# Degree-histogram batches on the vector engine: a small PSUM clear added in the key bank

A Trainium2 kernel in raw Bass, reviewed for correctness before it was run.

## The reference

~~~python
import numpy as np
import jax
import jax.numpy as jnp
def _softmax(x, axis=-1):
    return jax.nn.softmax(x, axis=axis)
def _gelu(x):
    return jax.nn.gelu(x, approximate=True)
def _silu(x):
    return jax.nn.silu(x)
def _sigmoid(x):
    return jax.nn.sigmoid(x)
def _layernorm(x, axis=-1, eps=1e-05):
    m = jnp.mean(x, axis=axis, keepdims=True)
    v = jnp.var(x, axis=axis, keepdims=True)
    return (x - m) / jnp.sqrt(v + eps)
def _scatter_add(tgt, idx, src, axis=0):
    return tgt.at[idx].add(src)
def _segment_sum(src, seg, n):
    return jax.ops.segment_sum(src, seg, n)
kernel_name = 'mk_gnn_preln_d2_gnn_r8_0a64fb'
def setup_inputs(seed: int=0):
    np.random.seed(seed)
    _w = jnp.asarray
    def _rec_inputs():
        import jax
        import jax.numpy as jnp
        _gk = jax.random.key(seed)
        x = -0.0005121 + 1.001 * jax.random.normal(jax.random.fold_in(_gk, 1), (12500, 32), jnp.float32)
        _s = jax.random.randint(jax.random.fold_in(_gk, 2), (100000,), 0, 12500, jnp.int32)
        _d = jax.random.randint(jax.random.fold_in(_gk, 3), (100000,), 0, 12500, jnp.int32)
        _loop = jnp.arange(12500, dtype=jnp.int32)
        src = jnp.concatenate([_s, _d, _loop])
        dst = jnp.concatenate([_d, _s, _loop])
        _o = jnp.argsort(dst, stable=True)
        src = src[_o]
        dst = dst[_o]
        edge_attr_32 = 0.000216709 + 1.00012 * jax.random.normal(jax.random.fold_in(_gk, 12), (212500, 32), jnp.float32)
        edge_attr_4 = 0.000714719 + 1.00021 * jax.random.normal(jax.random.fold_in(_gk, 13), (212500, 4), jnp.float32)
        return (x, src, dst, edge_attr_32, edge_attr_4)
    x, src, dst, edge_attr_32, edge_attr_4 = _rec_inputs()
    def _L0_gnn_setup():
        import jax, jax.numpy as jnp
        import numpy as np
        N_NODES = 12500
        key = jax.random.key(seed)
        k1, k2, k3, k4 = jax.random.split(key, 4)
        features = jax.random.normal(k1, (N_NODES, 32), dtype=jnp.float32)
        src = jax.random.randint(k2, (200000,), 0, N_NODES, dtype=jnp.int64)
        dst = jax.random.randint(k3, (200000,), 0, N_NODES, dtype=jnp.int64)
        weight = jax.random.normal(k4, (32, 32), dtype=jnp.float32) * (1.0 / np.sqrt(32.0))
        bias = jnp.zeros((32,), dtype=jnp.float32)
        return {'features': features, 'src': src, 'dst': dst, 'weight': weight, 'bias': bias}
    _L0_gnn_all = _L0_gnn_setup()
    _L0_gnn_in = {k: v for k, v in _L0_gnn_all.items() if k in ('weight', 'bias')}
    del _L0_gnn_all
    def _L1_gnn_setup():
        import jax, jax.numpy as jnp
        import numpy as np
        MUL = 8
        N_NODES = 12500
        N_EDGES = 100000
        EDGE_DIM = 32
        MLP_DIM = 64
        W_NUMEL = 4 * MUL * MUL
        ALPHA = 0.25
        C110 = 1.0 / np.sqrt(3.0)
        SI_SCALE = 1.0 / np.sqrt(MUL)
        key = jax.random.key(seed)
        ks = jax.random.split(key, 10)
        node_attr = jax.random.normal(ks[0], (N_NODES, 4 * MUL), dtype=jnp.float32)
        edge_index = jax.random.randint(ks[1], (2, N_EDGES), 0, N_NODES, dtype=jnp.int64)
        edge_sh = jax.random.normal(ks[2], (N_EDGES, 4), dtype=jnp.float32)
        edge_feat = jax.random.normal(ks[3], (N_EDGES, EDGE_DIM), dtype=jnp.float32)
        W1 = jax.random.normal(ks[4], (EDGE_DIM, MLP_DIM), dtype=jnp.float32) / np.sqrt(EDGE_DIM)
        b1 = jnp.zeros((MLP_DIM,), dtype=jnp.float32)
        W2 = jax.random.normal(ks[5], (MLP_DIM, W_NUMEL), dtype=jnp.float32) / np.sqrt(MLP_DIM)
        b2 = jnp.zeros((W_NUMEL,), dtype=jnp.float32)
        si_w0 = jax.random.normal(ks[6], (MUL, MUL), dtype=jnp.float32)
        si_w1 = jax.random.normal(ks[7], (MUL, MUL), dtype=jnp.float32)
        return {'node_attr': node_attr, 'edge_index': edge_index, 'edge_sh': edge_sh, 'edge_feat': edge_feat, 'W1': W1, 'b1': b1, 'W2': W2, 'b2': b2, 'si_w0': si_w0, 'si_w1': si_w1}
    _L1_gnn_all = _L1_gnn_setup()
    _L1_gnn_in = {k: v for k, v in _L1_gnn_all.items() if k in ('W1', 'b1', 'W2', 'b2', 'si_w0', 'si_w1')}
    del _L1_gnn_all
    return {'x': x, 'src': src, 'dst': dst, 'edge_attr_32': edge_attr_32, 'edge_attr_4': edge_attr_4, 'L0_gnn_weight': _L0_gnn_in['weight'], 'L0_gnn_bias': _L0_gnn_in['bias'], 'L1_gnn_W1': _L1_gnn_in['W1'], 'L1_gnn_b1': _L1_gnn_in['b1'], 'L1_gnn_W2': _L1_gnn_in['W2'], 'L1_gnn_b2': _L1_gnn_in['b2'], 'L1_gnn_si_w0': _L1_gnn_in['si_w0'], 'L1_gnn_si_w1': _L1_gnn_in['si_w1']}
def reference(x, src, dst, edge_attr_32, edge_attr_4, L0_gnn_weight, L0_gnn_bias, L1_gnn_W1, L1_gnn_b1, L1_gnn_W2, L1_gnn_b2, L1_gnn_si_w0, L1_gnn_si_w1):
    import jax
    import jax.numpy as jnp
    def _L0_gnn_ref(features, src, dst, weight, bias):
        import jax, jax.numpy as jnp
        import numpy as np
        N_NODES = 12500
        n = features.shape[0]
        ones = jnp.ones(src.shape[0], dtype=features.dtype)
        deg_out = jax.ops.segment_sum(ones, src, num_segments=n)
        deg_in = jax.ops.segment_sum(ones, dst, num_segments=n)
        norm_src = jax.lax.rsqrt(jnp.maximum(deg_out, 1.0))
        norm_dst = jax.lax.rsqrt(jnp.maximum(deg_in, 1.0))
        h = features * norm_src[:, None]
        msgs = h[src]
        agg = jax.ops.segment_sum(msgs, dst, num_segments=n)
        agg = agg * norm_dst[:, None]
        out = agg @ weight + bias
        return jax.nn.relu(out)
    def _L1_gnn_ref(node_attr, edge_index, edge_sh, edge_feat, W1, b1, W2, b2, si_w0, si_w1):
        import jax, jax.numpy as jnp
        import numpy as np
        MUL = 8
        N_NODES = 12500
        N_EDGES = 100000
        EDGE_DIM = 32
        MLP_DIM = 64
        W_NUMEL = 4 * MUL * MUL
        ALPHA = 0.25
        C110 = 1.0 / np.sqrt(3.0)
        SI_SCALE = 1.0 / np.sqrt(MUL)
        n = node_attr.shape[0]
        e = edge_sh.shape[0]
        h = jax.nn.relu(edge_feat @ W1 + b1)
        w = (h @ W2 + b2).reshape(e, 4, MUL, MUL)
        w_000, w_011, w_101, w_110 = (w[:, 0], w[:, 1], w[:, 2], w[:, 3])
        s = node_attr[:, :MUL]
        v = node_attr[:, MUL:].reshape(n, MUL, 3)
        src, dst = (edge_index[0], edge_index[1])
        s_e = s[src]
        v_e = v[src]
        sh0 = edge_sh[:, 0]
        sh1 = edge_sh[:, 1:4]
        m0 = ALPHA * (jnp.einsum('ei,eio->eo', s_e * sh0[:, None], w_000) + C110 * jnp.einsum('eim,em,eio->eo', v_e, sh1, w_110))
        m1 = ALPHA * (jnp.einsum('ei,em,eio->eom', s_e, sh1, w_011) + jnp.einsum('eim,eio->eom', v_e * sh0[:, None, None], w_101))
        out0 = jax.ops.segment_sum(m0, dst, num_segments=n)
        out1 = jax.ops.segment_sum(m1.reshape(e, MUL * 3), dst, num_segments=n).reshape(n, MUL, 3)
        out0 = out0 + SI_SCALE * (s @ si_w0)
        out1 = out1 + SI_SCALE * jnp.einsum('nim,io->nom', v, si_w1)
        return jnp.concatenate([out0, out1.reshape(n, MUL * 3)], axis=-1)
    edge_index = jnp.stack([src, dst])
    h = jnp.maximum(_layernorm(x, axis=-1), 0.0)
    x = x + _L0_gnn_ref(h, src, dst, L0_gnn_weight, L0_gnn_bias)
    h = jnp.maximum(_layernorm(x, axis=-1), 0.0)
    x = x + _L1_gnn_ref(h, edge_index, edge_attr_4, edge_attr_32, L1_gnn_W1, L1_gnn_b1, L1_gnn_W2, L1_gnn_b2, L1_gnn_si_w0, L1_gnn_si_w1)
    return x
_drawn_inputs = setup_inputs
def setup_inputs(seed=0):
    import zlib
    import numpy as np
    out = dict(_drawn_inputs(seed))
    spreads = {'L0_gnn_bias': (0.0, 0.1), 'L1_gnn_b1': (0.0, 0.1), 'L1_gnn_b2': (0.0, 0.1)}
    factors = {}
    for name, (base, spread) in spreads.items():
        noise = np.random.default_rng([zlib.crc32(name.encode()), seed]).standard_normal(out[name].shape)
        drawn = base * np.exp(spread * noise) if base else spread * noise
        out[name] = jnp.asarray(drawn.astype(out[name].dtype))
    for name, factor in factors.items():
        out[name] = (out[name] * factor).astype(out[name].dtype)
    return out
~~~

## The kernel before

This version passed the check below.

Parts that the change does not touch are left out, as marked.

~~~python
from contextlib import ExitStack
import numpy as np
import concourse.bass as bass
from concourse import mybir
ALU = mybir.AluOpType
ACT = mybir.ActivationFunctionType
F32 = mybir.dt.float32
BF16 = mybir.dt.bfloat16
I32 = mybir.dt.int32
AX = mybir.AxisListType.X
P = 128
N_NODES, N_EDGES = 12500, 212500
FEAT, HID, MUL = 32, 64, 8
BR = 4
BLOCK = P * BR
BLOCKS = -(-N_NODES // BLOCK)
NR = BLOCKS * BR
NODES = P * NR
BR_LOG, BLOCK_LOG = BR.bit_length() - 1, BLOCK.bit_length() - 1
TILES = 8
CHUNK = TILES * P
RING = 4
CHUNKS = -(-N_EDGES // (CHUNK * RING)) * RING
ITERS = CHUNKS // RING
WIN = 68
ACC_W = NODES + WIN
EARLY = 28
EARLY_ITERS = EARLY // RING
A_ITERS = EARLY // 2
A_UNITS = A_ITERS * (RING + 2)
REG_ITERS = ITERS - EARLY_ITERS
UNITS = ((0, 0), (0, 1), (1, 0), (0, 2), (0, 3), (1, 1))
LOOK = 1
FIRST_ROWS = 2
N_PARAMS = 7 + RING
EPS = 1e-5
ALPHA, C110, SI_SCALE = 0.25, 1.0 / np.sqrt(3.0), 1.0 / np.sqrt(float(MUL))
HB = 16
QUAD = 4
QUADS = HB // QUAD
HBATCH = CHUNKS * TILES // HB
TABLE_PARTS = 5
PART_BLOCKS = BLOCKS // TABLE_PARTS
EARLY_LINKS = 5
CENTRED = 4
MID_LINKS = 16
SUMMED = 6 * MUL
MW = SUMMED + 3 * MUL
GROUP = 16
GROUP_LOG = GROUP.bit_length() - 1
GROUPS = -(-NODES // (P * GROUP))
MADE = TILES - 1
LAST_TILES = -(-(N_EDGES - (CHUNKS - 1) * CHUNK) // P)
M_ALL = RING * (REG_ITERS - A_ITERS) - 1
def gnn_program(nc, x_rows, src_all, src_chunks, src_rows, dst_all, dst_chunks, edge_t, sh_chunks,
# ... lines 56 to 60 left out
    with ExitStack() as ctx:
        def sb(name, shape, dt=F32):
            return ctx.enter_context(nc.sbuf_tensor(name, shape, dt))
        def sem(name):
            return ctx.enter_context(nc.semaphore(name))
        table1 = nc.dram_tensor("table1", [NODES, FEAT], F32).ap()
        table2 = nc.dram_tensor("table2", [NODES, FEAT], F32).ap()
        bounds = nc.dram_tensor("bounds", [2, CHUNKS], F32).ap()
        ps = ctx.enter_context(nc.psum_tensor("ps", [P, 8, 512], F32))
        W_BANK, R_BANK, H_BANK, S_BANK = 0, 2, 4, 6
        KEY_BANK = H_BANK + 1
# ... lines 72 to 108 left out
        T_ALL = CHUNKS * TILES
# ... lines 110 to 126 left out
        early_src = ef[:, :].bitcast(I32)
        early_digit = ps[:, W_BANK:W_BANK + 2, :].rearrange("p b e -> p (b e)").bitcast(I32)
        early_sel = flat_b[:, CHUNK:CHUNK + TILES * NR].rearrange("p (t r) -> p t r", r=NR)
        early_p = hid[:, :, :].rearrange("p b e -> p (b e)")
# ... lines 131 to 137 left out
        o += FEAT * GROUP
        key = ps[:, KEY_BANK, 0:P].bitcast(I32)
        iota_r_ps = ps[:, KEY_BANK, P:P + NR]
        keys = flat_a[:, o:o + RING * P].bitcast(I32).rearrange("p (j e) -> p j e", e=P)
        assert o + RING * P <= 2 * TILES * P
        assert (P + NR) * QUAD <= 2 * o
        PIECE = GROUPS * GROUP * FEAT // A_ITERS
# ... lines 145 to 156 left out
        later = early_r_all[0:1, 0:2 * later_w].rearrange("a (b c) -> a b c", b=2)
        early_norm = ps[:, KEY_BANK, 2 * P:2 * P + TILES]
        early_mean = ps[:, KEY_BANK, 2 * P + TILES:2 * P + 2 * TILES]
        early_x = flat_q[:, TILES * (FEAT + 3):TILES * (2 * FEAT + 3)].rearrange("p (t f) -> p t f", f=FEAT)
        src_loaded, dst_loaded, dstc_loaded, x_loaded, par_loaded = (
# ... lines 162 to 241 left out
        staged2 = flat_hn[:, 0:BLOCK]
        mid_ps = ps[:, W_BANK, 0:BR * (FEAT + 1)].rearrange("p (r f) -> p r f", f=FEAT + 1)
        fin_ps = ps[:, S_BANK, 256:256 + BR * FEAT].rearrange("p (r f) -> p r f", f=FEAT)
        GATH = 16 * TILES
        def taken(alone):
# ... lines 247 to 263 left out
        def number(i, j):
            return RING * i + (j - RING * A_ITERS)
        w_ps = [ps[:, W_BANK + 2 * b:W_BANK + 2 * b + 2, :].rearrange("p b (u w) -> p (b u) w", w=256)
                for b in range(2)]
        block = ctx.enter_context(nc.Block())
# ... lines 269 to 395 left out
        def _(act):
# ... lines 397 to 508 left out
            for n in range(-(-NR // 4)):
                k = min(4, NR - 4 * n)
                act.wait_ge(turned, n + 1)
                dest = acc_a[96:P, bass.ds(4 * n // BR * BLOCK, BLOCK)].rearrange(
                    "f (p r) -> f r p", r=BR)[:, 4 * n % BR:4 * n % BR + k, :]
                act.activation(dest, ps[0:32, S_BANK + n % 2, 0:128 * k].rearrange("f (r p) -> f r p", p=P),
                               ACT.Copy).then_inc(turned_used, 1)
            def relu(i, j, h):
                if isinstance(i, int) and i >= ITERS:
                    return
                act.wait_ge(hidden_psum, 2 * (RING * i + j) + h + 1)
                act.activation(hid[0:HID, h, :], ps[0:HID, H_BANK + h, :], ACT.Relu,
                               bias=b1_s[:, 0:1]).then_inc(hidden_ready, 1)
            def coefs(i, j):
# ... lines 523 to 558 left out
        def _(pe):
            windows = [counter(pe, f"pe_windows{k}") for k in range(2)]
            deg = ps[:, H_BANK, 0:NR]
            pe.wait_ge(zero_ready, 1)
            pe.matmul(deg, zero_b, zero_b[:, 0:NR], start=True, stop=False, skip_group_check=True)
# ... lines 564 to 570 left out
                    mm.then_inc(hist_used, 1)
            with pe.Fori(0, HBATCH // 2) as i:
                count(i)
            pe.matmul(deg, zero_b, zero_b[:, 0:NR], start=False, stop=True,
                      skip_group_check=True).then_inc(degrees_done, 1)
            def segment_sums(oh, rows, b, done, tiles):
                for t in range(tiles):
                    r = rows(t)
                    mm = pe.matmul(ps[0:r.shape[1], S_BANK + b, 0:WIN], r, oh(t),
                                   start=(t == 0), stop=(t == tiles - 1))
                mm.then_inc(done, 1)
            def window_sums(c, rows, b, done, layer):
                span = pe.value_load(row_i[0:1, 1, bass.ds(c, 1)], min_val=0, max_val=NODES)
                with pe.Fori(0, span + 1, WIN):
                    pe.reg_add(windows[layer], windows[layer], 1)
                    pe.wait_ge(opened[layer], pe.snap(windows[layer]))
                    segment_sums(lambda t: onehot[:, b, t, :], rows, b, done, tiles_of(c))
            def take(n, c, b, rows):
                pe.wait_ge(onehot1_ready, n + 1)
                wait(pe, added1, n - 1)
                window_sums(c, rows, b, seg1_done, 0)
            def early_norms(e):
                pe.wait_ge(early_p_ready, e + 1)
                for t in range(TILES):
                    mm = pe.matmul(ps[:, W_BANK + t // 4, NR * (t % 4):NR * (t % 4 + 1)],
                                   early_p[:, P * t:P * (t + 1)], norm_src[:, :], start=True, stop=True)
                mm.then_inc(early_norm_psum, 1)
            def source_rows(m, b):
                if isinstance(m, int) and m >= M_ALL:
                    return
                pe.wait_ge(source_ready, m + 1)
                wait(pe, row_made, m - 1)
                for k in range(GROUPS):
                    for n in range(3):
                        mm = pe.matmul(ps[:, R_BANK + b, :], source[:, b, k, :], split[n][:, k, :],
                                       start=(k == 0 and n == 0), stop=(k == GROUPS - 1 and n == 2))
                mm.then_inc(rows_psum, 1)
            def beside_early(i, last=False):
                for pos, (is_early, k) in enumerate(UNITS):
                    n = len(UNITS) * i + pos
                    if last and pos == FIRST_ROWS:
                        source_rows(0, 0)
                    if is_early:
                        pe.wait_ge(early_g_ready, 2 * i + k + 1)
                        take(n, 2 * i + k, pos % 2, lambda t: early_g[:, t, :])
                    else:
                        if UNITS[(pos + 1) % len(UNITS)][0]:
                            early_norms(2 * i + UNITS[pos + 1][1])
                        pe.wait_ge(gathered[k], landed1(i, False, k))
                        take(n, RING * i + (EARLY + k), pos % 2, lambda t: g[:, k, t, :])
            def alone(i):
                for j in range(RING):
                    source_rows(number(i, j) + 1, (j + 1) % 2)
                    pe.wait_ge(gathered[j], landed1(i, True, j))
                    if not is_last(i, j, REG_ITERS):
                        pe.wait_ge(row_made, number(i, j) + 1)
                    take(RING * i + (A_UNITS - RING * A_ITERS + j), RING * i + (EARLY + j), j % 2,
                         lambda t: g[:, j, t, :])
                    if j == LOOK:
                        next_block(pe, blocks1, final_blocks(pe, RING * i + (EARLY + LOOK)), mid_block)
            blocks1 = counter(pe, "pe_blocks1")
            def mid_block(b):
                pe.wait_ge(mid_go, b + 1)
                for r in range(BR):
                    mm = pe.matmul(mid_ps[:, r, :], by_column(staged1)[:, r, :],
                                   w_l0_s[:, :], start=True, stop=True)
                mm.then_inc(mid_ready, 1)
            pe.wait_ge(acc_a_clear, 1)
            beside_early(0)
            with pe.Fori(1, A_ITERS - 1) as i:
                beside_early(i)
            pe.wait_ge(split_ready, 1)
            beside_early(A_ITERS - 1, True)
            pe.wait_ge(par_loaded, 16 * N_PARAMS)
            with pe.Fori(A_ITERS, REG_ITERS - 1) as i:
                alone(i)
            alone(REG_ITERS - 1)
            other_blocks(pe, blocks1, mid_block)
            pe.wait_ge(table2_ready, BLOCKS)
            for n in range(-(-NR // 4)):
                wait(pe, turned_used, n - 1)
                for r in range(4 * n, min(NR, 4 * n + 4)):
                    k = (r - 4 * n) * P
                    mm = pe.transpose(ps[0:32, S_BANK + n % 2, k:k + P], hn[:, r, :], ident[:, :])
                mm.then_inc(turned, 1)
            def half(i, j, ahead):
                j, h = j + ahead // 2, ahead % 2
                return i + j // RING, j % RING, h
            def beyond(i, j, h):
                return isinstance(i, int) and i >= ITERS
            def hidden(i, j):
                if beyond(i, j, 0):
                    return
                k = 2 * (RING * i + j)
                pe.wait_ge(ef_in[j], 16 * (i + 1))
                wait(pe, hidden_ready, k)
                for at in (0, 256):
                    for h in range(2):
                        row = 64 * (j % 2) + 32 * h
                        mm = pe.matmul(ps[0:HID, H_BANK + h, at:at + 256], w1_s[row:row + 32, :],
                                       ef[row:row + 32, 512 * (j // 2) + at:512 * (j // 2) + at + 256], start=True,
                                       stop=True, tile_position=(row, 0))
                mm.then_inc(hidden_psum, 2)
            def weights(i, j, h):
                if beyond(i, j, h):
                    return
                k = 2 * (RING * i + j) + h
                pe.wait_ge(hidden_ready, k + 1)
                wait(pe, weights_used, k - 1)
                for t in range(half_tiles(RING * i + j, h)):
                    mm = pe.matmul(w_ps[h][:, t, :], hid[:, h, P * t:P * t + P], w2_s[:, :], start=True, stop=True)
                mm.then_inc(weights_ready, 1)
            def messages_of(b):
                return lambda t: msgs[:, b, t, :]
            def layer2(i):
                for j in range(RING):
                    c = RING * i + j
                    b = j % 2
                    weights(*half(i, j, 2))
                    weights(*half(i, j, 3))
                    hidden(i + (j + 2) // RING, (j + 2) % RING)
                    pe.wait_ge(onehot2_ready, c + 1)
                    pe.wait_ge(messages_ready, c + 1)
                    wait(pe, added2, c - 1)
                    window_sums(c, messages_of(b), b, seg2_done, 1)
                    if j == LOOK:
                        next_block(pe, blocks2, final_blocks(pe, RING * i + (LOOK - 1)), out_block)
            hidden(0, 0)
            pe.wait_ge(weights_scaled, 1)
            weights(0, 0, 0)
            weights(0, 0, 1)
            hidden(0, 1)
            pe.wait_ge(turned_used, -(-NR // 4))
            blocks2 = counter(pe, "pe_blocks2")
            def out_block(b):
                pe.wait_ge(fin_go, b + 1)
                for r in range(BR):
                    mm = pe.matmul(fin_ps[:, r, :], by_column(staged2)[:, r, :], sel_s[:, :],
                                   start=True, stop=True)
                mm.then_inc(fin_ready, 1)
            over_iterations(pe, layer2)
            other_blocks(pe, blocks2, out_block)
        @block.vector
        def _(dve):
            extra = dve.alloc_register("dve_extra")
            sums = [counter(dve, f"dve_sums{k}") for k in range(2)]
            dve.sem_inc(opened[0], 1)
            dve.sem_inc(opened[1], 1)
            copied = dve.alloc_register("dve_copied")
            dve.reg_mov(extra, 0)
            dve.reg_mov(copied, 0)
            chain = [0]
            def link(ins):
                chain[0] += 1
                ins.then_inc(dve_chain, 1)
                dve.wait_ge(dve_chain, chain[0])
            def rows(ap, n):
                return ap[:, :, None].to_broadcast([P, NR, n])
            def inverse_root(y, number, times_v, link):
                n = y.shape[1]
                dve.sem_inc(root_asked, 1)
                dve.wait_ge(root_given, number)
                t = stat[:, 0, 0:n]
                link(dve.reciprocal(y, root[:, 0:n]))
                link(dve.scalar_tensor_tensor(out=t, in0=y, scalar=-0.5, in1=y, op0=ALU.mult, op1=ALU.mult))
                link(times_v(t))
                link(dve.scalar_tensor_tensor(out=y, in0=t, scalar=1.5, in1=y, op0=ALU.add, op1=ALU.mult))
            dve.memset(zero[:, :], 0.0).then_inc(zero_made, 1)
            dve.memset(one[:, :], 1.0).then_inc(zero_made, 1)
            dve.memset(w2_s[:, :], 0.0).then_inc(params_clear, 1)
            dve.memset(zero_b, 0.0).then_inc(zero_ready, 1)
            link(dve.memset(g[:, :, :, FEAT:FEAT + 1], 1.0))
            link(dve.memset(eps[:, :], EPS))
            dve.wait_ge(iota_done, 2)
            for iota, m in ((iota_p, P), (iota_r, NR)):
                link(dve.tensor_copy(iota, iota_all[:, 0:m, None].to_broadcast([P, m, QUAD])))
            dve.wait_ge(src_loaded, 16)
            link(dve.tensor_scalar(src_p, src_i, BR_LOG, P - 1, ALU.logical_shift_right, ALU.bitwise_and))
            link(dve.tensor_scalar(src_b, src_i, BLOCK_LOG, BR_LOG, ALU.logical_shift_right,
                                   ALU.logical_shift_left))
            link(dve.scalar_tensor_tensor(out=src_r, in0=src_i, scalar=BR - 1, in1=src_b,
                                          op0=ALU.bitwise_and, op1=ALU.bitwise_or))
            link(dve.tensor_scalar(low_i, src_i.rearrange("p (c t) -> p c t", t=TILES)[:, :, MADE],
                                   GROUP - 1, None, ALU.bitwise_and))
            link(dve.tensor_copy(low[:, :], low_i))
            for k in range(GROUPS):
                link(dve.tensor_scalar(first[:, k:k + 1], part[:, :], float(P * k), None, ALU.add))
            link(dve.tensor_copy(dig_p, src_p))
            link(dve.tensor_copy(dig_r, src_r))
            def count(i):
                for b in range(2):
                    n = 2 * i + b
                    wait(dve, hist_used, n - 1)
                    for iota, dig, oh, m in ((iota_p, dig_p, oh_p, P), (iota_r, dig_r, oh_r, NR)):
                        for k in range(QUADS):
                            ins = dve.tensor_tensor(
                                oh[:, b, k, :, :], iota,
                                dig[:, None, bass.ds(n * HB + k * QUAD, QUAD)].to_broadcast([P, m, QUAD]),
                                ALU.is_equal)
                    ins.then_inc(hist_ready, 1)
            count(0)
            with dve.Fori(1, HBATCH // 2) as i:
                count(i)
            dve.wait_ge(degrees_done, 1)
            dve.wait_ge(variances_made, 1)
            link(dve.scalar_tensor_tensor(out=stat[:, 1, :], in0=ps[:, H_BANK, 0:NR], scalar=1.0, in1=stat[:, 3, :],
                                          op0=ALU.max, op1=ALU.mult))
            inverse_root(norm_src[:, :], 1, lambda t: dve.tensor_tensor(t, t, stat[:, 1, :], ALU.mult), link)
            for k in range(TABLE_PARTS):
                part_r = slice(k * PART_BLOCKS * BR, (k + 1) * PART_BLOCKS * BR)
                dve.scalar_tensor_tensor(
                    out=hn[:, part_r, :], in0=xc[:, part_r, :], scalar=0.0,
                    in1=norm_src[:, part_r, None].to_broadcast([P, PART_BLOCKS * BR, FEAT]),
                    op0=ALU.max, op1=ALU.mult).then_inc(table1_ready, 1)
            dve.memset(whole[:, GROUPS - 1, :], 0.0).then_inc(whole_clear, 1)
            dve.wait_ge(dstc_loaded, 16)
            dve.tensor_reduce(mm_c[:, 0, :], dst_c, AX, ALU.min).then_inc(bounds_done, 1)
            dve.tensor_reduce(mm_c[:, 1, :], dst_c, AX, ALU.max).then_inc(bounds_done, 1)
            dve.wait_ge(dst_loaded, 16)
            link(dve.tensor_copy(dst_rel[:, :], dst_i))
            dve.memset(acc_a[:, :], 0.0).then_inc(acc_a_clear, 1)
            link(dve.memset(early_g[:, :, FEAT:FEAT + 1], 1.0))
            dve.wait_ge(bounds_in, 32)
            link(dve.tensor_tensor(dst_rel[:, :].rearrange("p (c t) -> p c t", t=TILES),
                                   dst_rel[:, :].rearrange("p (c t) -> p c t", t=TILES),
                                   bound[:, 0, :, None].to_broadcast([P, CHUNKS, TILES]), ALU.subtract))
            link(dve.tensor_copy(row_i[:, 0, :], bound[0:1, 0, :]))
            link(dve.tensor_tensor(row_i[:, 1, :], bound[0:1, 1, :], bound[0:1, 0, :], ALU.subtract))
            link(dve.memset(later, float(NODES - 1)))
            link(dve.tensor_copy(later[:, 0, 0:CHUNKS - 1], bound[0:1, 0, 1:CHUNKS]))
            shift, k = 1, 0
            while shift < CHUNKS:
                link(dve.tensor_tensor(later[:, 1 - k, 0:CHUNKS], later[:, k, 0:CHUNKS],
                                       later[:, k, shift:shift + CHUNKS], ALU.min))
                shift, k = 2 * shift, 1 - k
            link(dve.tensor_copy(row_i[:, 2, :], later[:, k, 0:CHUNKS]))
            link(dve.tensor_scalar(row_i[:, 2, :], row_i[:, 2, :], BLOCK_LOG, None, ALU.logical_shift_right))
            dve.sem_inc(rows_ready, 1)
            def make_onehot(c, b, done):
                dve.tensor_tensor(onehot[:, b, :, :], iota_all[:, None, 0:WIN].to_broadcast([P, TILES, WIN]),
                                  dst_rel[:, bass.ds(c * TILES, TILES)][:, :, None].to_broadcast([P, TILES, WIN]),
                                  ALU.is_equal).then_inc(done, 1)
            def add_sums(at, b, layer, done):
                m = (FEAT + 1, MW)[layer]
                here = acc_a[0:m, bass.ds(at, WIN)]
                dve.tensor_tensor(here, here, ps[0:m, S_BANK + b, 0:WIN], ALU.add).then_inc(done, 1)
            def bounds_of(c):
                return (dve.value_load(row_i[0:1, 0, bass.ds(c, 1)], min_val=0, max_val=NODES - 1),
                        dve.value_load(row_i[0:1, 1, bass.ds(c, 1)], min_val=0, max_val=NODES))
            def wait_sums(layer):
                dve.reg_add(sums[layer], sums[layer], 1)
                dve.wait_ge((seg1_done, seg2_done)[layer], dve.snap(sums[layer]))
            def more_windows(c, b, base, span, layer):
                with dve.If(span > WIN - 1):
                    dve.reg_add(copied, copied, 1)
                    dve.tensor_copy(dst_x[:, :], dst_rel[:, bass.ds(c * TILES, TILES)]).then_inc(x_copied, 1)
                    with dve.Fori(WIN, span + 1, WIN) as off:
                        dve.wait_ge(x_copied, dve.snap(copied))
                        dve.reg_add(extra, extra, 1)
                        n = dve.snap(extra)
                        dve.tensor_scalar(dst_x[:, :], dst_x[:, :], -float(WIN), None, ALU.add).then_inc(x_shifted, 1)
                        dve.wait_ge(x_shifted, n)
                        dve.tensor_tensor(onehot[:, b, :, :], iota_all[:, None, 0:WIN].to_broadcast([P, TILES, WIN]),
                                          dst_x[:, :, None].to_broadcast([P, TILES, WIN]),
                                          ALU.is_equal).then_inc(opened[layer], 1)
                        wait_sums(layer)
                        at = nc.s_assert_within(base + off, min_val=0, max_val=NODES - 1)
                        add_sums(at, b, layer, x_added)
                        dve.wait_ge(x_added, n)
            def make_source(m, j, b, load):
                if isinstance(m, int) and m >= M_ALL:
                    return
                dve.wait_ge(keys_in[j], 16 * (load + 1))
                wait(dve, source_ready, m)
                dve.tensor_scalar(key, keys[:, j, :], GROUP_LOG, None, ALU.logical_shift_right).then_inc(key_ready, 1)
                dve.wait_ge(key_ready, m + 1)
                for k in range(0, GROUPS, 2):
                    n = min(2, GROUPS - k)
                    ins = dve.tensor_tensor(source[:, b, k:k + n, :], key[:, None, :].to_broadcast([P, n, P]),
                                            first[:, k:k + n, None].to_broadcast([P, n, P]), ALU.is_equal)
                ins.then_inc(source_ready, 1)
            def choose(m, c, j, b):
                if isinstance(m, int) and m >= M_ALL:
                    return
                dve.wait_ge(rows_psum, m + 1)
                wait(dve, row_made, m)
                dve.scalar_tensor_tensor(
                    out=chosen.rearrange("p f b -> p b f"),
                    in0=iota_all[:, 0:GROUP, None].to_broadcast([P, GROUP, FEAT]), scalar=low[:, bass.ds(c, 1)],
                    in1=ps[:, R_BANK + b, :].rearrange("p (b f) -> p b f", f=FEAT),
                    op0=ALU.is_equal, op1=ALU.mult).then_inc(chosen_ready, 1)
                dve.wait_ge(chosen_ready, m + 1)
                dve.tensor_reduce(g[:, j, MADE, 0:FEAT], chosen, AX, ALU.add).then_inc(row_made, 1)
            def next_rows(i, j):
                m = number(i, j)
                i1, j1 = i + (j + 1) // RING, (j + 1) % RING
                i2, j2 = i + (j + 2) // RING, (j + 2) % RING
                make_source(m + 2, j2, j % 2, i2 - A_ITERS)
                choose(m + 1, RING * i1 + (EARLY + j1), j1, (j + 1) % 2)
            def early_onehots(e):
                dve.wait_ge(early_src_in, 16 * (e + 1))
                dve.tensor_scalar(early_digit, early_src, BR_LOG, P - 1, ALU.logical_shift_right,
                                  ALU.bitwise_and).then_inc(early_digits, 1)
                dve.wait_ge(early_digits, e + 1)
                dve.tensor_scalar(early_p, early_digit, part[:, 0:1], None,
                                  ALU.is_equal).then_inc(early_p_ready, 1)
                dve.tensor_tensor(early_r, iota_r_ps[:, None, :].to_broadcast([P, TILES, NR]),
                                  dig_r[:, bass.ds(e * TILES, TILES)][:, :, None].to_broadcast([P, TILES, NR]),
                                  ALU.is_equal).then_inc(early_r_ready, 1)
                dve.wait_ge(kept, EARLY)
                kept_rows = early[:, bass.ds(e * (TILES * FEAT), TILES * FEAT)].rearrange("p (t f) -> p t f", f=FEAT)
                dve.tensor_reduce(early_mean, kept_rows, AX, ALU.add).then_inc(early_chain, 1)
                dve.wait_ge(early_chain, EARLY_LINKS * e + 1)
                dve.tensor_scalar(early_mean, early_mean, -1.0 / FEAT, None, ALU.mult).then_inc(early_chain, 1)
                dve.wait_ge(early_chain, EARLY_LINKS * e + 2)
                dve.tensor_tensor(early_x, kept_rows, early_mean[:, :, None].to_broadcast([P, TILES, FEAT]),
                                  ALU.add).then_inc(early_chain, 1)
            def early_rows(e):
                dve.wait_ge(early_norm_psum, e + 1)
                dve.wait_ge(early_r_ready, e + 1)
                for b in range(2):
                    half = slice(4 * b, 4 * b + 4)
                    ins = dve.tensor_tensor(early_sel[:, half, :], early_r[:, half, :],
                                            ps[:, W_BANK + b, 0:4 * NR].rearrange("p (t r) -> p t r", r=NR), ALU.mult)
                ins.then_inc(early_chain, 1)
                dve.wait_ge(early_chain, EARLY_LINKS * e + 4)
                dve.tensor_reduce(early_norm, early_sel, AX, ALU.add).then_inc(early_chain, 1)
                dve.wait_ge(early_chain, EARLY_LINKS * e + 5)
                dve.scalar_tensor_tensor(
                    out=early_g[:, :, 0:FEAT],
                    in0=early_x,
                    scalar=0.0, in1=early_norm[:, :, None].to_broadcast([P, TILES, FEAT]),
                    op0=ALU.max, op1=ALU.mult).then_inc(early_g_ready, 1)
            def take(n, c, b):
                base, span = bounds_of(c)
                wait_sums(0)
                wait(dve, added1, n)
                add_sums(base, b, 0, added1)
                more_windows(c, b, base, span, 0)
                dve.sem_inc(opened[0], 1)
                dve.sem_inc(joined1, 1)
            def split_piece(n):
                here = slice(n * PIECE, (n + 1) * PIECE) if isinstance(n, int) else bass.ds(n * PIECE, PIECE)
                full, high, middle, rest = (t.rearrange("p k w -> p (k w)")[:, here] for t in (whole, *split))
                dve.tensor_copy(high, full).then_inc(split_chain, 1)
                dve.wait_ge(split_chain, 3 * n + 1)
                dve.tensor_tensor(full, full, high, ALU.subtract).then_inc(split_chain, 1)
                dve.wait_ge(split_chain, 3 * n + 2)
                dve.sem_inc(split_step, 1)
                dve.tensor_copy(middle, full).then_inc(split_chain, 1)
                dve.wait_ge(split_chain, 3 * n + 3)
                ins = dve.tensor_tensor(rest, full, middle, ALU.subtract)
                if isinstance(n, int) and n == A_ITERS - 1:
                    ins.then_inc(split_ready, 1)
            def beside_early(i, last=False):
                for pos, (is_early, k) in enumerate(UNITS):
                    if last and pos == 0:
                        make_source(0, 0, 0, 0)
                        make_source(1, 1, 1, 0)
                    if last and pos == FIRST_ROWS + 1:
                        choose(0, RING * A_ITERS + EARLY, 0, 0)
                    nxt_i, nxt_pos = (i, pos + 1) if pos + 1 < len(UNITS) else (i + 1, 0)
                    nxt_early, nxt_k = UNITS[nxt_pos]
                    if nxt_early:
                        early_onehots(2 * i + nxt_k)
                    if is_early:
                        early_rows(2 * i + k)
                    take(len(UNITS) * i + pos, 2 * i + k if is_early else RING * i + (EARLY + k), pos % 2)
            def alone(i):
                for j in range(RING):
                    next_rows(i, j)
                    if j == LOOK:
                        final = final_blocks(dve, RING * i + (EARLY + LOOK))
                    n = RING * i + (A_UNITS - RING * A_ITERS + j)
                    take(n, RING * i + (EARLY + j), j % 2)
                    if j == LOOK:
                        def block_of_sums(b):
                            dve.wait_ge(added1, n + 1)
                            dve.sem_inc(sums_there, 1)
                            mid_block(b)
                        next_block(dve, blocks1, final, block_of_sums)
            early_r_ready, early_chain = sem("early_r_ready"), sem("early_chain")
            blocks1 = counter(dve, "dve_blocks1")
            def mid_block(b):
                step = [0]
                def link(ins):
                    step[0] += 1
                    ins.then_inc(mid_chain, 1)
                    dve.wait_ge(mid_chain, b * MID_LINKS + step[0])
                dve.tensor_copy(staged1, acc_a[0:FEAT + 1, bass.ds(b * BLOCK, BLOCK)]).then_inc(mid_go, 1)
                x_b, hn_b = block_columns(x, b), block_columns(hn, b)
                xc_b, new_x, squares = (xc[:, k * BR:(k + 1) * BR, :] for k in range(3))
                degree, y, total = (stat[:, 1 + k, 0:BR] for k in range(3))
                dve.wait_ge(mid_ready, b + 1)
                link(dve.tensor_scalar(degree, mid_ps[:, :, FEAT], 1.0, None, ALU.max))
                inverse_root(y, 2 * b + 2, lambda t: dve.tensor_tensor(t, t, degree, ALU.mult), link)
                link(dve.tensor_tensor(xc_b, mid_ps[:, :, 0:FEAT], y[:, :, None].to_broadcast([P, BR, FEAT]), ALU.mult))
                link(dve.tensor_tensor(xc_b, xc_b, b_l0_s[:, None, :].to_broadcast([P, BR, FEAT]), ALU.add))
                dve.scalar_tensor_tensor(out=new_x, in0=xc_b, scalar=0.0, in1=x_b, op0=ALU.max, op1=ALU.add)
                link(dve.scalar_tensor_tensor(out=x_b, in0=xc_b, scalar=0.0, in1=x_b, op0=ALU.max, op1=ALU.add))
                link(dve.tensor_reduce(total, new_x, AX, ALU.add))
# ... lines 972 to 1105 left out
def kernel(x, src, dst, edge_attr_32, edge_attr_4, L0_gnn_weight, L0_gnn_bias, L1_gnn_W1, L1_gnn_b1,
# ... lines 1107 to 1145 left out
    aps = {k: nc.dram_tensor(k, v.shape, mybir.dt.from_np(v.dtype), kind="ExternalInput").ap()
           for k, v in arrays.items()}
    out = nc.dram_tensor("out", (NODES, FEAT), F32, kind="ExternalOutput").ap()
# ... lines 1149 to 1152 left out
~~~

## The change

Each batch of the degree histogram builds one-hot tiles for the matmuls that count sources. The change also clears, after each batch, one fp32 column of the PSUM bank that holds the key and the iota row. The column lies just past the iota row, so no stored value is overwritten. The matmul handshake of the histogram stays as it was.

~~~diff
--- before.py
+++ after.py
@@ -767,8 +767,9 @@
                                 oh[:, b, k, :, :], iota,
                                 dig[:, None, bass.ds(n * HB + k * QUAD, QUAD)].to_broadcast([P, m, QUAD]),
                                 ALU.is_equal)
                     ins.then_inc(hist_ready, 1)
+                    dve.memset(ps[:, KEY_BANK, NR + P:NR + P + 1], 0.0)
             count(0)
             with dve.Fori(1, HBATCH // 2) as i:
                 count(i)
             dve.wait_ge(degrees_done, 1)
~~~

## The check

The check is the build for the chip, then a run in the instruction-level simulator with its race detector on. The run must end, and the outputs must be finite and agree with the reference within bounds. The ways it can end:

A. it passes
B. a data race: two accesses to the same memory (SBUF, PSUM or DRAM) that nothing orders, a PSUM bank conflict among them
C. a semaphore race: a wait that different increments can meet, or an increment or clear that is not ordered with a wait and can change what the wait sees
D. deadlock or hang: instructions wait on each other for ever, whether the build finds the cycle, the simulator stops, or the run times out
E. NaN or inf turns up in an output or on the way
F. wrong values: finite, but they differ from the reference by more than the check allows
G. a read of memory that was never written or still holds another tile's data, or an access out of bounds
H. the build refuses the kernel: no space, an operand or instruction that the hardware rules do not allow, or a check of the builder such as low-precision accumulation
I. the chip stops the program with an error

## The review, before the run

**Geometry.** `BLOCK` is 512, so `BLOCKS` is 25, `NR` is 100 and `P` is 128. `KEY_BANK` is `H_BANK + 1`, which is 5. The memset writes fp32 column 228 of bank 5 on all 128 partitions.

In that bank `key` holds columns 0–127, `iota_r_ps` 128–227, `early_norm` 256–263 and `early_mean` 264–271. Column 228 belongs to none of them, so no bytes overlap. The column is inside the 512-word bank and fp32 is a legal PSUM write, so the build has no reason to refuse it.

**Counts.** `HBATCH` is 208·8/16 = 104. `count(0)` plus `Fori(1, 52)` runs 52 bodies of two batches, which makes 104 memsets. The memset carries no increment. `ins.then_inc(hist_ready, 1)` still sits on the last one-hot instruction, so `hist_ready` and `hist_used` keep their totals. No wait changes, so a hang or a semaphore race has no source here.

**Against TensorE.** During the histogram PE accumulates into `deg = ps[:, H_BANK, 0:NR]`, which is bank 4. The memset is in bank 5, so the two do not share a bank. PE first writes `H_BANK + h` with h = 1 in `hidden`, long after the histogram. This pair is safe.

**Against VectorE itself.** Successive memsets write the same zeros to the same column and the queue is in order. The existing kernel already relies on in-order completion: in `mid_block` the unlinked write of `new_x` is covered by the link on the next instruction. After the loop, the linked `scalar_tensor_tensor` into `stat[:, 1, :]` completes behind the last memset. Later DVE uses of `key`, `early_norm` and `early_mean` are therefore safe.

**Against ScalarE: the place of least trust.** `early_onehots` reads `iota_r_ps`, so some engine must fill it. The DVE prologue is shown in full up to the helper definitions, and it never writes it. It builds `iota_p` and `iota_r`, and it sets the last column of `early_g` to 1.0 for the early units before waiting for `bounds_in`, yet there is no copy into `iota_r_ps`.

GpSimd and DMA cannot write PSUM. The likely writers are ScalarE in its omitted prologue, or DVE in the omitted lines after 972.

If ScalarE writes it, the visible DVE wait that would cover the later read is `dve.wait_ge(root_given, number)` in `inverse_root`, provided ScalarE supplies that root. That wait comes after the whole histogram, so it orders the copy before `early_onehots` but not against the new memsets.

Inside `count` the only DVE wait is on `hist_used`, which comes from PE. Nothing visible would order a ScalarE write to columns 128–227 against a DVE write to column 228.

Disjoint columns do not help. The Trainium skill's PSUM page says that two different engines on one bank and 32-partition quadrant collide even at different addresses. The memset covers all four quadrants and is issued 104 times. Before the change no visible DVE code touched bank 5 in this phase, so an early ScalarE copy would have needed no guard.

If the copy is instead a DVE instruction in the omitted main sequence, bank 5 belongs to DVE alone until layer 2. The change is then harmless. The shown lines do not close this question.

**Values.** No visible code reads the zeros written to column 228. Wrong values, NaN or an unwritten read would need an unseen alias.

**Chances.** A 0.42, B 0.52, C 0.01, D 0.01, E 0.01, F 0.01, G 0.01, H 0.01, I 0.00.

Forecast: B

## The result

The version failed with a data race.

~~~text
RaceCondition: Single-core race (core 0)
WRITE(ps) without proper synchronization with prior op WRITE(ps) which is DVE instruction #31, but this WRITE is only synchronized with DVE instructions through #22.
Prior Instruction I-5965 : DVE Memset out=[dt.float32@ps_set+2788:[[4096, 128], [1, 1]]] mode=Const constant=0 
Current Instruction I-5974 : DVE Memset out=[dt.float32@ps_set+2788:[[4096, 128], [1, 1]]] mode=Const constant=0 
~~~

## The repair

A later version passed the same check. Against the failing version:

~~~diff
--- before.py
+++ after.py
@@ -751,30 +751,32 @@
             link(dve.scalar_tensor_tensor(out=src_r, in0=src_i, scalar=BR - 1, in1=src_b,
                                           op0=ALU.bitwise_and, op1=ALU.bitwise_or))
             link(dve.tensor_scalar(low_i, src_i.rearrange("p (c t) -> p c t", t=TILES)[:, :, MADE],
                                    GROUP - 1, None, ALU.bitwise_and))
             link(dve.tensor_copy(low[:, :], low_i))
             for k in range(GROUPS):
                 link(dve.tensor_scalar(first[:, k:k + 1], part[:, :], float(P * k), None, ALU.add))
             link(dve.tensor_copy(dig_p, src_p))
             link(dve.tensor_copy(dig_r, src_r))
+            port_free = sem("port_free")
             def count(i):
                 for b in range(2):
                     n = 2 * i + b
                     wait(dve, hist_used, n - 1)
                     for iota, dig, oh, m in ((iota_p, dig_p, oh_p, P), (iota_r, dig_r, oh_r, NR)):
                         for k in range(QUADS):
                             ins = dve.tensor_tensor(
                                 oh[:, b, k, :, :], iota,
                                 dig[:, None, bass.ds(n * HB + k * QUAD, QUAD)].to_broadcast([P, m, QUAD]),
                                 ALU.is_equal)
                     ins.then_inc(hist_ready, 1)
-                    dve.memset(ps[:, KEY_BANK, NR + P:NR + P + 1], 0.0)
+                    wait(dve, port_free, n)
+                    dve.memset(ps[:, KEY_BANK, NR + P:NR + P + 1], 0.0).then_inc(port_free, 1)
             count(0)
             with dve.Fori(1, HBATCH // 2) as i:
                 count(i)
             dve.wait_ge(degrees_done, 1)
             dve.wait_ge(variances_made, 1)
             link(dve.scalar_tensor_tensor(out=stat[:, 1, :], in0=ps[:, H_BANK, 0:NR], scalar=1.0, in1=stat[:, 3, :],
                                           op0=ALU.max, op1=ALU.mult))
             inverse_root(norm_src[:, :], 1, lambda t: dve.tensor_tensor(t, t, stat[:, 1, :], ALU.mult), link)
             for k in range(TABLE_PARTS):
~~~

## Which parts matter

Each of these was run through the same check:

- only the part of the repair at lines 760 to 760 (from `def count(i):`) of the failing version: failed with a data race, as before

## Why

**The fault.** The added line `dve.memset(ps[:, KEY_BANK, NR + P:NR + P + 1], 0.0)` writes the same PSUM column in every batch. It carries no increment, and nothing makes one memset wait for the one before. The message's address confirms the place. Bank 5 of 512 fp32 words plus column 228 is 2560 + 228 = 2788, the offset `ps_set+2788` in both the prior and the current instruction.

**Which trips.** The instructions of the vector block can be counted from its start.

- Four memsets (`zero`, `one`, `w2_s`, `zero_b`) are 1–4, and the linked memsets of `g` and `eps` are 5–6.
- The two iota copies are 7–8. `src_p`, `src_b`, `src_r`, `low_i` and `low` are 9–13.
- `GROUPS` is ceil(12800 / 2048) = 7, so the `first` columns are 14–20.
- `dig_p` is 21 and `dig_r` is 22.

Then `count(0)` begins. Batch 0 issues two kinds of one-hot times `QUADS` = 4, which gives instructions 23–30, and its memset is 31. This matches "DVE instruction #31". The current instruction is the memset of batch 1, nine instructions later, as I-5965 and I-5974 also suggest.

**Why the tool sees no order.** The last own-engine wait before batch 0 is the one inside `link(dve.tensor_copy(dig_r, src_r))`. It proves instructions through 22, the figure in the message. Inside `count` the only wait is `wait(dve, hist_used, n - 1)`, which for n = 1 asks for zero, so batch 1 learns nothing new.

Later trips have the same gap, although the run stopped at the first pair. For batch n, `hist_used` at n − 1 shows that PE finished batch n − 2. That goes back to `hist_ready`, which is raised by the last one-hot instruction, before that batch's memset. So the wait covers neither of the two preceding memsets. It does cover the one-hots, because `oh[:, b]` is reused every second batch.

**The repair.** Two lines do the work. `.then_inc(port_free, 1)` makes the completion of each memset visible. `wait(dve, port_free, n)` holds memset n until n earlier ones have completed. Only these memsets raise `port_free`, and its value can be no more than n at that point, so the wait is exact. At n = 0 it asks for nothing.

This is a real ordering of the two writes, not a way of hiding them. The line `port_free = sem("port_free")` only allocates the semaphore. Run alone it failed with a data race as before, so it is needed by the other two but cures nothing. The increment without the wait, and the wait without the increment, were not run. By the counts the first would leave the order unproved, and the second would block at n = 1.

Removing the memset also removes the fault, since that is the earlier version, which passed. No visible code reads the zeros in column 228: `relu` reads all of bank 5 on partitions 0–63, but only after the matmuls of `hidden` have overwritten it there.

**What is not settled.** The bodies of `wait` and of PE's `count` are left out. The reading of `hist_used` rests on their visible parts and on the figure 22.

## On a chip

Harm on a chip is unlikely: both writes come from one engine and put the same zero in a column that no visible code reads before `hidden` overwrites it, so the stored result is the same in either order. That rests on the code; the bank collisions that the Trainium skill's PSUM page describes are between two different engines or between two TensorE writes, and no chip run is shown. With a reader, the missing wait could matter, because the skill's VectorE perf-modes page says that the drain between operations does not make data visible to the next one.

## The review in hindsight

The letter was right but the mechanism was not. The review put its weight on a ScalarE write in bank 5 that would collide with the memset. The repair adds only a semaphore that VectorE both raises and waits on, and then passes with the race detector on. That speaks against any such unordered access.

The real pair was considered and dismissed: "Successive memsets write the same zeros to the same column and the queue is in order." It was assumed that issue order on one engine counts as order.

The support offered, `new_x` in `mid_block`, does not show that. There a wait on a later instruction's increment stands between the write and its use. In `count` no wait on any VectorE completion after `dig_r` reaches the second memset.

The code showed what the kernel treats as necessary. `make_source` has `wait(dve, source_ready, m)` before VectorE rewrites `key` in the same bank. `take` has `wait(dve, added1, n)` before `add_sums`. Tracing `wait(dve, hist_used, n - 1)` back to the instruction that raises `hist_ready`, which precedes the memset, would have found the gap without any omitted line.

The address, the disjoint columns and the unchanged `hist_ready` totals were worked out correctly.

## What to carry to other kernels

When an instruction is added to a loop body in hand-synchronised code, pair it with itself on the next trip: here two VectorE writes to the same bytes needed a completion wait between them to pass the race detector, even though the values are equal. A wait on one trip's increment covers at most the instructions up to the one that carries it, so anything placed after that one is outside that trip's handshake. Allocating a semaphore orders nothing until both the increment and the wait are in place.
